# Decay-gated rotary attention with gated output norm and feed-forward block

A Trainium2 kernel in raw Bass, and a series of changes to it. Each change is traced through the code, then its result is given.

Each engine runs its own hand-synchronised program; in the attention part every engine loops over the eight key/value heads `g`, and all but the sync engine, which issues the loads, walk one shared list, `PLAN`. The tensor engine makes rotary projections, scores, outputs and transposes in PSUM banks. The scalar engine splits weights into high parts, swaps rotary halves and evaluates the decay exponentials; the pool engine writes the low parts and sine products, and the vector engine combines products and adds into `x`. Order between engines comes from semaphores, most of them `Signal` objects, where `now(g, k)` means count `k` of this pass and `last(g, k)` count `k` of the pass before, which a starting credit meets in pass 0. Most rings have two slots or one, so a refill waits for the reader of the slot's earlier contents.

## The inputs

The reference program's inputs, by name, type and shape:

~~~text
L0_attn_hidden_states: float32 [4, 256, 512]
L0_attn_Wq: float32 [4096, 512]
L0_attn_Wk: float32 [1024, 512]
L0_attn_Wv: float32 [1024, 512]
L0_attn_Wo: float32 [512, 4096]
L0_attn_Wg: float32 [4096, 512]
L0_attn_Win: float32 [32, 512]
L0_attn_dt_bias: float32 [32]
L0_attn_A_log_bias: float32 [32]
L0_attn_gnorm_w: float32 [128]
L0_ffn_w_gate: float32 [1376, 512]
L0_ffn_w_up: float32 [1376, 512]
L0_ffn_w_down: float32 [512, 1376]
~~~

## The kernel

This version passes the check below. Parts that the changes do not touch are left out, as marked.

~~~python
from contextlib import ExitStack
import concourse.bass as bass
from concourse import mybir
from concourse.bass import ds
P = 128
B, L, HID = 4, 256, 512
H, KVH, D = 32, 8, 128
REP = H // KVH
FF = 1376
TOK = B * L
NT = TOK // P
KT = HID // P
FT = -(-FF // P)
FP = FT * P
HALF = 512
NH2 = TOK // HALF
EPS = 1e-5
BIG = 1e30
ALU = mybir.AluOpType
ACT = mybir.ActivationFunctionType
F32, F32R, F16 = mybir.dt.float32, mybir.dt.float32r, mybir.dt.float16
AX = mybir.AxisListType.X
X_SCALE = 2048.0
INNER = 2.0 ** -3
class Signal:
    def __init__(self, ctx, nc, name, per=1, credit=False):
        self.sem, self.per, self.credit = ctx.enter_context(nc.semaphore(name)), per, credit
    def start(self, eng):
        if self.credit:
            eng.sem_inc(self.sem, self.per)
    def now(self, g, k):
        return (g + int(self.credit)) * self.per + k
    def last(self, g, k):
        assert self.credit and k >= 1
        return g * self.per + k
class Norm:
    def __init__(self, ctx, nc, tag, x, ident, hi, lo, scale):
        sb = lambda n, s, d=F32: ctx.enter_context(nc.sbuf_tensor(f"{n}_{tag}", s, d))
# ... lines 39 to 46 left out
        sem = lambda n: ctx.enter_context(nc.semaphore(f"{n}_{tag}"))
# ... lines 48 to 50 left out
    def pool(self, eng):
        eng.memset(self.eps[:, :], EPS).then_inc(self.consts, 1)
        eng.memset(self.power[:, :], -0.5).then_inc(self.consts, 1)
        eng.wait_ge(self.consts, 2)
        eng.wait_ge(self.aggr, NT)
        eng.tensor_tensor(self.var[:, :], self.mv[:, :, 1], self.eps[:, :], ALU.add).then_inc(self.veps, 1)
        eng.wait_ge(self.veps, 1)
        eng.tensor_tensor(self.rstd[:, :], self.var[:, :], self.power[:, :], ALU.pow).then_inc(self.rstd_ready, 1)
    def vector_stats(self, eng, t):
        eng.bn_stats(self.parts[:, t, :], self.x[:, t, :]).then_inc(self.stat, 1)
        eng.wait_ge(self.stat, t + 1)
        eng.bn_aggr(self.mv[:, t, :], self.parts[:, t, :]).then_inc(self.aggr, 1)
    def vector_norm(self, eng):
        eng.wait_ge(self.aggr, NT)
        eng.wait_ge(self.rstd_ready, 1)
        for t in range(NT):
            eng.tensor_scalar(self.xn[:, t, :], self.x[:, t, :], self.mv[:, t, 0:1], self.rstd[:, t:t + 1],
                              ALU.subtract, ALU.mult).then_inc(self.xn_ready, 1)
    def vector_lo(self, eng, banks):
        for t in range(NT):
            eng.wait_ge(self.hi_done, t + 1)
            hi = self.hi[:, :, t * P:(t + 1) * P]
            eng.scalar_tensor_tensor(out=self.lo[:, :, t * P:(t + 1) * P],
                                     in0=banks[t % 2][:, :].rearrange("p (k n) -> p k n", k=KT), scalar=self.scale,
                                     in1=hi.bitcast(F32) if hi.dtype == F32R else hi,
                                     op0=ALU.mult, op1=ALU.subtract).then_inc(self.lo_done, 1)
    def scalar_hi(self, eng, banks):
        for t in range(NT):
            eng.wait_ge(self.t_ready, t + 1)
            eng.activation(self.hi[:, :, t * P:(t + 1) * P], banks[t % 2][:, :].rearrange("p (k n) -> p k n", k=KT),
                           ACT.Copy, scale=self.scale).then_inc(self.hi_done, 1)
    def tensor(self, eng, banks):
        for t in range(NT):
            eng.wait_ge(self.xn_ready, t + 1)
            if t >= 2:
                eng.wait_ge(self.lo_done, t - 1)
            for k in range(KT):
                last = eng.transpose(banks[t % 2][:, k * P:(k + 1) * P], self.xn[:, t, k * P:(k + 1) * P],
                                     self.ident[:, :])
            last.then_inc(self.t_ready, 1)
def feed_forward(nc, tag, first, x, out_scale, ident, ones, const_in, x_in, weights, ternary, out):
    with ExitStack() as ctx:
        sb = lambda n, s, d=F32: ctx.enter_context(nc.sbuf_tensor(f"{n}_{tag}", s, d))
        sem = lambda n: ctx.enter_context(nc.semaphore(f"{n}_{tag}"))
        sig = lambda n, per: Signal(ctx, nc, f"{n}_{tag}", per, credit=True)
        bank = lambda n: ctx.enter_context(nc.psum_tensor(f"{n}_{tag}", [P, HALF], F32))
# ... lines 97 to 113 left out
        NQ = 4
        CH = KT * FP // NQ
        N_W = FF * HID
# ... lines 117 to 147 left out
        def _(pool):
            norm.pool(pool)
            if first:
                for m in (1, 2):
                    pool.wait_ge(thresh, 2 * (m + 1))
                    for c in range(NQ):
                        pool.tensor_scalar(flat(q[m])[:, c * CH:(c + 1) * CH], raw[m][:, c * CH:(c + 1) * CH],
                                           below[:, m:m + 1], None, ALU.is_lt).then_inc(neg_done[m], 1)
# ... lines 156 to 286 left out
def attention_inputs(nc, x, ident, ones, x_hi, x_lo, stats, tri_in, w_v_in, w_in_in, dt_bias_in, a_log_in,
                     v_dram, g_dram):
    with ExitStack() as ctx:
        sb = lambda n, s, d=F32: ctx.enter_context(nc.sbuf_tensor(n, s, d))
        sem = lambda n: ctx.enter_context(nc.semaphore(n))
        bank = lambda n: ctx.enter_context(nc.psum_tensor(n, [P, HALF], F32))
# ... lines 293 to 301 left out
        pre, mag, e, u, ln_u, d, rest, ru, corr, pos, a, g, G = map(
            wide, "pre mag expo one_plus ln_u back rest recip corr pos a_exp g cum".split())
        norm = Norm(ctx, nc, "attn", x, ident, x_hi, x_lo, 1.0)
        t_bank = [bank("at0"), bank("at1")]
# ... lines 306 to 308 left out
        cleared = sem("win_cleared")
        split_hi, split_lo = sem("split_hi"), sem("split_lo")
        pre_ready, pre_copied, nat_ready, step = sem("pre_ready"), sem("pre_copied"), sem("nat_ready"), sem("dt_step")
        act_step = sem("dt_act_step")
        cum_ready, cum_copied, gt_ready, gt_copied = sem("cum_ready"), sem("cum_copied"), sem("gt_ready"), \
# ... lines 314 to 333 left out
        def _(pool):
            for m in (win_hi, win_lo):
                pool.memset(m[:, :, :].bitcast(F32), 0.0).then_inc(cleared, 1)
            norm.pool(pool)
            pool.wait_ge(split_hi, 1)
            pool.wait_ge(cleared, 2)
            pool.tensor_tensor(win_lo[:, :, 0:H], win_raw[:, :, :], win_hi[:, :, 0:H].bitcast(F32),
                               ALU.subtract).then_inc(split_lo, 1)
            for k in range(KT):
                pool.wait_ge(split_hi, k + 2)
                pool.tensor_tensor(wv_lo[:, k, :], wv_raw[:, k, :], wv_hi[:, k, :].bitcast(F32),
                                   ALU.subtract).then_inc(split_lo, 1)
        @block.scalar
        def _(act):
            act.wait_ge(loaded["win"], 16)
            act.wait_ge(cleared, 2)
            act.activation(win_hi[:, :, 0:H], win_raw[:, :, :], ACT.Copy).then_inc(split_hi, 1)
            act.wait_ge(loaded["wv"], 16)
            for k in range(KT):
                act.activation(wv_hi[:, k, :], wv_raw[:, k, :], ACT.Copy).then_inc(split_hi, 1)
            norm.scalar_hi(act, t_bank)
            act.wait_ge(loaded["bias"], 16)
# ... lines 356 to 359 left out
            def v_copy(n):
                t, s = n // 2, n % 2
                act.wait_ge(v_ready, n + 1)
                act.activation(v[:, t, s * HALF:(s + 1) * HALF], v_bank[n % 2][:, :], ACT.Copy).then_inc(v_copied, 1)
            act.wait_ge(step, 1)
            act.activation(mag[:, :], pre[:, :], ACT.Abs).then_inc(act_step, 1)
            act.wait_ge(act_step, 1)
            act.activation(e[:, :], mag[:, :], ACT.Exp, scale=-1.0).then_inc(act_step, 1)
            act.wait_ge(loaded["alog"], 16)
            act.activation(a[:, :], a_log[:, :], ACT.Exp).then_inc(act_step, 1)
            act.wait_ge(step, 2)
            act.activation(ln_u[:, :], u[:, :], ACT.Ln).then_inc(act_step, 1)
            v_copy(0)
# ... lines 373 to 383 left out
        def _(dve):
# ... lines 385 to 389 left out
            def own(ins):
                done[0] += 1
                ins.then_inc(step, 1)
                dve.wait_ge(step, done[0])
            dve.wait_ge(nat_ready, 1)
            own(dve.tensor_copy(pre[:, :], b[2][:, 0:NT * H]))
# ... lines 396 to 414 left out
        def _(pe):
            norm.tensor(pe, t_bank)
            pe.wait_ge(norm.lo_done, NT)
            pe.wait_ge(split_hi, 1)
            pe.wait_ge(split_lo, 1)
            for s in range(2):
                cols = slice(s * HALF, (s + 1) * HALF)
                for k in range(KT):
                    for n, (w, xs) in enumerate(((win_hi, x_hi), (win_hi, x_lo), (win_lo, x_hi))):
                        last = pe.matmul(b[s][:, :], w[:, k, :], xs[:, k, cols], start=k + n == 0,
                                         stop=k == KT - 1 and n == 2)
                last.then_inc(pre_ready, 1)
            pe.wait_ge(pre_copied, 2)
            for t in range(NT):
                last = pe.transpose(b[2][:, t * H:(t + 1) * H], pre_t[:, t * P:(t + 1) * P], ident[0:H, 0:H])
            last.then_inc(nat_ready, 1)
            def project_v(n):
                t, s = n // 2, n % 2
                if n >= 2:
                    pe.wait_ge(v_copied, n - 1)
                for k in range(KT):
                    for m, (xs, w) in enumerate(((x_hi, wv_hi), (x_lo, wv_hi), (x_hi, wv_lo))):
                        last = pe.matmul(v_bank[n % 2][:, :], xs[:, k, t * P:(t + 1) * P],
                                         w[:, k, s * HALF:(s + 1) * HALF], start=k + m == 0,
                                         stop=k == KT - 1 and m == 2)
                last.then_inc(v_ready, 1)
            pe.wait_ge(split_hi, 1 + KT)
            pe.wait_ge(split_lo, 1 + KT)
            project_v(0)
            project_v(1)
            pe.wait_ge(loaded["tri"], 16)
            pe.wait_ge(step, 9)
            pe.matmul(b[0][:, 0:NT * H], tri[:, :], g[:, :], start=True, stop=True).then_inc(cum_ready, 1)
            pe.matmul(b[1][:, 0:NT * H], ones[:, :], g[:, :], start=True, stop=True).then_inc(cum_ready, 1)
            project_v(2)
            pe.wait_ge(cum_copied, 1)
            for s in range(2):
                for t in range(4):
                    tt = 4 * s + t
                    last = pe.transpose(b[2 + s][0:H, t * P:(t + 1) * P], G[:, tt * H:(tt + 1) * H], ident[:, :])
                last.then_inc(gt_ready, 1)
            for n in range(3, 2 * NT):
                project_v(n)
PLAN = [(step[0], int(step[1])) for step in (
    "W0 W1 K0 K1 Q0 Q1 Q2 W2 Q3 E0 Q4 Q5 Q6 E1 Q7 G0 G1 S0 W3 G2 Y0 S1 G3 Y1 E2 T0 G4 O0 Y2 T1 S2 G5 Y3 E3 T2 O1 G6 "
    "Y4 T3 S3 G7 Y5 T4 O2 Y6 T5 O3 Y7 T6 O4 O5 T7 O6 O7").split()]
NR = 2 + 2 * REP
SHARED = [p for p in PLAN if p[0] in "GO"]
BLOCKS = ((0, 0), (0, 1), (1, 1))
def attention(nc, x, ident, x_hi, x_lo, stats, w_q_in, w_k_in, w_g_in, w_o_in, table_in, gnorm_in, v_dram, g_dram):
    with ExitStack() as ctx:
        sb = lambda n, s, d=F32: ctx.enter_context(nc.sbuf_tensor(n, s, d))
        sem = lambda n: ctx.enter_context(nc.semaphore(n))
        sig = lambda n, per: Signal(ctx, nc, n, per, credit=True)
        bank = lambda n: ctx.enter_context(nc.psum_tensor(n, [P, HALF], F32))
        cos, sin, mask = sb("cos", [P, HALF]), sb("sin_signed", [P, HALF]), sb("causal_mask", [P, HALF])
        gnorm, eps4, power = sb("gnorm", [P, 1]), sb("eps4", [P, REP]), sb("neg_half", [P, REP])
        raw_k, raw_g = sb("raw_k", [P, KT, D]), sb("raw_g", [P, KT, HALF])
        raw_qo = sb("raw_qo", [P, KT, HALF])
        w = {n: (sb(f"w{n}_hi", [P, KT, D if n == "k" else HALF], F32R),
                 sb(f"w{n}_lo", [P, KT, D if n == "k" else HALF], F32R)) for n in "kqgo"}
        raw = {"k": raw_k, "q": raw_qo, "g": raw_g, "o": raw_qo}
        k_t, q_t = sb("k_t", [P, TOK]), sb("q_t", [P, REP, TOK])
        v = sb("v", [P, NT, D])
        g_rows = sb("g_rows", [P, 2, REP, L])
        g_masked = sb("g_masked", [P, REP, P])
        prob = sb("prob", [P, 2, len(BLOCKS), REP, P])
        rot_a, rot_b = sb("rot_cos", [P, 2, HALF]), sb("rot_sin", [P, 2, HALF])
        z = sb("z", [P, 4, REP, D])
        z_hi, z_lo = sb("z_t_hi", [P, 2, REP, P], F32R), sb("z_t_lo", [P, 2, REP, P], F32R)
        junk = sb("squares", [P, REP, D], F16)
        sumsq, sum_eps, rinv = sb("sumsq", [P, NT, REP]), sb("sum_eps", [P, NT, REP]), sb("rinv", [P, NT, REP])
        head = sb("head_stats", [P, 2 * NT + B, REP])
        rot_bank, mul_bank, s_bank = [bank("r0"), bank("r1")], [bank("j0"), bank("j1")], [bank("s0"), bank("s1")]
        y_bank, z_bank = bank("y"), bank("zt")
        table_loaded, consts_ready = sem("table_loaded"), sem("attn_consts")
        ld_k, ld_g, ld_v = (Signal(ctx, nc, f"load_{n}", 16) for n in "kgv")
        ld_qo = Signal(ctx, nc, "load_qo", 32)
        ld_rows = [Signal(ctx, nc, f"load_rows{n}", 32) for n in range(2)]
        hi_done, lo_done = sig("w_hi_done", 4), sig("w_lo_done", 4)
        rot_ready, cos_done, swap_done = sig("rot_ready", NR), sig("cos_done", NR), sig("swap_done", NR)
        sin_done, rot_done = sig("sin_done", NR), sig("rot_done", NR)
        mul_ready = sig("mul_ready", len(SHARED))
        tanh_done, silu_done, x_added = sig("tanh_done", NT), sig("silu_done", NT), sig("x_added", NT)
# ... lines 499 to 503 left out
        head_copied = sig("head_copied", 1)
        def used(sg, g, n, ring):
            return sg.now(g, n - ring + 1) if n >= ring else sg.last(g, sg.per + n - ring + 1)
        def mul_at(what, t):
            return SHARED.index((what, t))
        block = ctx.enter_context(nc.Block())
        @block.sync
        def _(sp):
            for n, m in enumerate((cos, sin, mask)):
                sp.dma_start(m[:, :], table_in[:, n, :]).then_inc(table_loaded, 16)
            sp.dma_start(gnorm[:, :], gnorm_in).then_inc(table_loaded, 16)
            with sp.Fori(0, KVH) as g:
                pick = lambda a: a[ds(g, 1), :, :, :].rearrange("a p k n -> (a p) k n")
                sp.wait_ge(lo_done.sem, lo_done.last(g, 1))
                sp.dma_start(raw_k[:, :, :], pick(w_k_in)).then_inc(ld_k.sem, 16)
                sp.wait_ge(lo_done.sem, lo_done.last(g, 4))
                sp.dma_start(raw_qo[:, :, :], pick(w_q_in)).then_inc(ld_qo.sem, 16)
                sp.dma_start(raw_g[:, :, :], pick(w_g_in)).then_inc(ld_g.sem, 16)
                sp.wait_ge(lo_done.sem, lo_done.now(g, 2))
                sp.dma_start(raw_qo[:, :, :], pick(w_o_in)).then_inc(ld_qo.sem, 16)
                sp.wait_ge(y_ready.sem, y_ready.last(g, NT))
                sp.dma_start(v[:, :, :], pick(v_dram)).then_inc(ld_v.sem, 16)
                for b in range(B):
                    sp.wait_ge(decay_done.sem, decay_done.now(g, 3 * (b - 1)) if b >= 2 else
                               decay_done.last(g, 3 * (B + b - 1)))
                    sp.dma_start(g_rows[:, b % 2, :, :],
                                 g_dram[ds(g * REP, REP), b * L:(b + 1) * L].partition_broadcast(P)
                                 ).then_inc(ld_rows[b % 2].sem, 16)
        @block.gpsimd
        def _(pool):
            for sg in (lo_done, sin_done, mask_done, eps_done, rinv_done):
                sg.start(pool)
            pool.memset(eps4[:, :], 4 * EPS).then_inc(consts_ready, 1)
            pool.memset(power[:, :], -0.5).then_inc(consts_ready, 1)
            pool.wait_ge(consts_ready, 2)
            pool.wait_ge(table_loaded, 64)
            with pool.Fori(0, KVH) as g:
                def split_lo(n):
                    name = "kqgo"[n]
                    pool.wait_ge(hi_done.sem, hi_done.now(g, n + 1))
                    pool.tensor_tensor(w[name][1][:, :, :], raw[name][:, :, :], w[name][0][:, :, :].bitcast(F32),
                                       ALU.subtract).then_inc(lo_done.sem, 1)
                for what, n in PLAN:
                    if what == "W":
                        split_lo(n)
                    elif what in "KQ":
                        r = n if what == "K" else 2 + n
                        pool.wait_ge(swap_done.sem, swap_done.now(g, r + 1))
                        pool.tensor_tensor(rot_b[:, r % 2, :], rot_b[:, r % 2, :], sin[:, :],
                                           ALU.mult).then_inc(sin_done.sem, 1)
                    elif what == "E":
                        rows = g_rows[:, n % 2, :, :]
                        causal = mask[:, :].rearrange("p (h i) -> p h i", h=REP)
                        pool.wait_ge(ld_rows[n % 2].sem, ld_rows[n % 2].now(g, 16 * (n // 2 + 1)))
                        if n >= 1:
                            pool.wait_ge(decay_done.sem, decay_done.now(g, 3 * n))
                        else:
                            pool.wait_ge(decay_done.sem, decay_done.last(g, 3 * B))
                        pool.tensor_tensor(g_masked[:, :, :], rows[:, :, P:L], causal, ALU.add).then_inc(mask_done.sem, 1)
                        pool.tensor_tensor(rows[:, :, 0:P], rows[:, :, 0:P], causal, ALU.add).then_inc(mask_done.sem, 1)
                    elif what == "Y":
                        pool.wait_ge(square_done.sem, square_done.now(g, n + 1))
                        pool.tensor_tensor(sum_eps[:, n, :], sumsq[:, n, :], eps4[:, :], ALU.add).then_inc(eps_done.sem, 1)
                        pool.wait_ge(eps_done.sem, eps_done.now(g, n + 1))
                        pool.tensor_tensor(rinv[:, n, :], sum_eps[:, n, :], power[:, :], ALU.pow).then_inc(rinv_done.sem, 1)
        @block.scalar
        def _(act):
            for sg in (hi_done, swap_done, tanh_done, decay_done, square_done, zhi_done):
                sg.start(act)
            act.wait_ge(table_loaded, 64)
            with act.Fori(0, KVH) as g:
                def split_hi(n):
                    name = "kqgo"[n]
                    loaded, count = ((ld_k, 16), (ld_qo, 16), (ld_g, 16), (ld_qo, 32))[n]
                    act.wait_ge(loaded.sem, loaded.now(g, count))
                    user, k = ((rot_ready, 2), (rot_ready, NR), (mul_ready, mul_at("G", NT - 1) + 1),
                               (mul_ready, len(SHARED)))[n]
                    act.wait_ge(user.sem, user.last(g, k))
                    act.activation(w[name][0][:, :, :], raw[name][:, :, :], ACT.Copy).then_inc(hi_done.sem, 1)
                for what, n in PLAN:
                    if what == "W":
                        split_hi(n)
                    elif what in "KQ":
                        r = n if what == "K" else 2 + n
                        act.wait_ge(rot_ready.sem, rot_ready.now(g, r + 1))
                        act.wait_ge(rot_done.sem, used(rot_done, g, r, 2))
                        act.activation(rot_b[0:64, r % 2, :], rot_bank[r % 2][64:128, :], ACT.Copy)
                        act.activation(rot_b[64:128, r % 2, :], rot_bank[r % 2][0:64, :],
                                       ACT.Copy).then_inc(swap_done.sem, 1)
                    elif what == "E":
                        act.wait_ge(head_copied.sem, head_copied.now(g, 1))
                        act.wait_ge(y_ready.sem, used(y_ready, g, 2 * n + 1, 4))
                        act.wait_ge(mask_done.sem, mask_done.now(g, 2 * n + 2))
                        for m, (kc, qc) in enumerate(BLOCKS):
                            for h in range(REP):
                                if m == 0:
                                    rows, bias = g_rows[:, n % 2, h, 0:P], head[:, NT + 2 * n, h:h + 1]
                                elif m == 1:
                                    rows, bias = g_rows[:, n % 2, h, P:L], head[:, 2 * NT + n, h:h + 1]
                                else:
                                    rows, bias = g_masked[:, h, :], head[:, NT + 2 * n + 1, h:h + 1]
                                last = act.activation(prob[:, n % 2, m, h, :], rows, ACT.Exp, bias=bias)
                            last.then_inc(decay_done.sem, 1)
                    elif what == "G":
                        m = mul_at("G", n)
                        act.wait_ge(mul_ready.sem, mul_ready.now(g, m + 1))
                        act.wait_ge(zt_ready.sem, used(zt_ready, g, n, 4))
                        act.activation(z[:, n % 4, :, :].rearrange("p h e -> p (h e)"), mul_bank[m % 2][:, :], ACT.Tanh,
                                       scale=0.5).then_inc(tanh_done.sem, 1)
                    elif what == "Y":
                        act.wait_ge(y_ready.sem, y_ready.now(g, n + 1))
                        act.wait_ge(square_done.sem, used(square_done, g, n, 1))
                        for h in range(REP):
                            last = act.activation(junk[:, h, :], y_bank[:, h * D:(h + 1) * D], ACT.Square,
                                                  scale=(4.0 / D) ** 0.5, accum_out=sumsq[:, n, h:h + 1])
                        last.then_inc(square_done.sem, 1)
                    elif what == "T":
                        act.wait_ge(zt_ready.sem, zt_ready.now(g, n + 1))
                        o = mul_at("O", (n - 2) % NT) + 1
                        act.wait_ge(mul_ready.sem, mul_ready.now(g, o) if n >= 2 else mul_ready.last(g, o))
                        act.activation(z_hi[:, n % 2, :, :].rearrange("p h i -> p (h i)"), z_bank[:, :], ACT.Copy,
                                       scale=gnorm[:, 0:1]).then_inc(zhi_done.sem, 1)
        @block.vector
        def _(dve):
            for sg in (cos_done, rot_done, silu_done, prob_done, z_done, zlo_done, x_added, head_copied):
                sg.start(dve)
            dve.wait_ge(table_loaded, 64)
            with dve.Fori(0, KVH) as g:
                dve.wait_ge(decay_done.sem, decay_done.last(g, 3 * B))
                dve.wait_ge(prob_done.sem, prob_done.last(g, 3 * B))
                dve.tensor_copy(head[:, :, :], stats[:, :, ds(g * REP, REP)]).then_inc(head_copied.sem, 1)
                dve.wait_ge(score_ready.sem, score_ready.last(g, 3 * B))
                def rotate(r):
                    dve.wait_ge(sin_done.sem, sin_done.now(g, r + 1))
                    dve.wait_ge(cos_done.sem, cos_done.now(g, r + 1))
                    if r < 2:
                        dst = k_t[:, r * HALF:(r + 1) * HALF]
                    else:
                        s, h = (r - 2) // REP, (r - 2) % REP
                        dst = q_t[:, h, s * HALF:(s + 1) * HALF]
                    dve.tensor_tensor(dst, rot_a[:, r % 2, :], rot_b[:, r % 2, :], ALU.add).then_inc(rot_done.sem, 1)
                for what, n in PLAN:
                    if what in "KQ":
                        r = n if what == "K" else 2 + n
                        dve.wait_ge(swap_done.sem, swap_done.now(g, r + 1))
                        dve.wait_ge(rot_done.sem, used(rot_done, g, r, 2))
                        dve.tensor_tensor(rot_a[:, r % 2, :], rot_bank[r % 2][:, :], cos[:, :],
                                          ALU.mult).then_inc(cos_done.sem, 1)
                        if r >= 1:
                            rotate(r - 1)
                        if r == NR - 1:
                            rotate(r)
                    elif what == "S":
                        dve.wait_ge(head_copied.sem, head_copied.now(g, 1))
                        for m, (kc, qc) in enumerate(BLOCKS):
                            i = 3 * n + m
                            dve.wait_ge(score_ready.sem, score_ready.now(g, i + 1))
                            dve.wait_ge(decay_done.sem, decay_done.now(g, i + 1))
                            for h in range(REP):
                                p = prob[:, n % 2, m, h, :]
                                last = dve.scalar_tensor_tensor(out=p, in0=s_bank[i % 2][:, h * P:(h + 1) * P],
                                                                scalar=head[:, 2 * n + kc, h:h + 1], in1=p,
                                                                op0=ALU.mult, op1=ALU.mult)
                            last.then_inc(prob_done.sem, 1)
                    elif what == "G":
                        m = mul_at("G", n)
                        zt = z[:, n % 4, :, :].rearrange("p h e -> p (h e)")
                        dve.wait_ge(tanh_done.sem, tanh_done.now(g, n + 1))
                        dve.scalar_tensor_tensor(out=zt, in0=zt, scalar=1.0, in1=mul_bank[m % 2][:, :],
                                                 op0=ALU.add, op1=ALU.mult).then_inc(silu_done.sem, 1)
                    elif what == "Y":
                        dve.wait_ge(rinv_done.sem, rinv_done.now(g, n + 1))
                        dve.wait_ge(silu_done.sem, silu_done.now(g, n + 1))
                        for h in range(REP):
                            zt = z[:, n % 4, h, :]
                            last = dve.scalar_tensor_tensor(out=zt, in0=y_bank[:, h * D:(h + 1) * D],
                                                            scalar=rinv[:, n, h:h + 1], in1=zt,
                                                            op0=ALU.mult, op1=ALU.mult)
                        last.then_inc(z_done.sem, 1)
                    elif what == "T":
                        dve.wait_ge(zhi_done.sem, zhi_done.now(g, n + 1))
                        dve.scalar_tensor_tensor(out=z_lo[:, n % 2, :, :].rearrange("p h i -> p (h i)"),
                                                 in0=z_bank[:, :], scalar=gnorm[:, 0:1],
                                                 in1=z_hi[:, n % 2, :, :].rearrange("p h i -> p (h i)").bitcast(F32),
                                                 op0=ALU.mult, op1=ALU.subtract).then_inc(zlo_done.sem, 1)
                    elif what == "O":
                        m = mul_at("O", n)
                        dve.wait_ge(mul_ready.sem, mul_ready.now(g, m + 1))
                        dve.wait_ge(x_added.sem, x_added.last(g, n + 1))
                        dve.tensor_tensor(x[:, n, :], mul_bank[m % 2][:, :], x[:, n, :], ALU.add).then_inc(x_added.sem, 1)
        @block.tensor
        def _(pe):
            for sg in (rot_ready, mul_ready, score_ready, y_ready, zt_ready):
                sg.start(pe)
            def three_pass(out, a, b, k_range):
                for k in k_range:
                    for n, (i, j) in enumerate(((0, 0), (0, 1), (1, 0))):
                        last = pe.matmul(out, a(k)[i], b(k)[j], start=k == k_range[0] and n == 0,
                                         stop=k == k_range[-1] and n == 2)
                return last
            with pe.Fori(0, KVH) as g:
                def split_ready(n):
                    pe.wait_ge(hi_done.sem, hi_done.now(g, n + 1))
                    pe.wait_ge(lo_done.sem, lo_done.now(g, n + 1))
                def mul_free(m):
                    what, t = SHARED[(m - 2) % len(SHARED)]
                    sg = silu_done if what == "G" else x_added
                    pe.wait_ge(sg.sem, sg.now(g, t + 1) if m >= 2 else sg.last(g, t + 1))
                for what, n in PLAN:
                    if what in "KQ":
                        if n == 0:
                            split_ready("KQ".index(what))
                        r = n if what == "K" else 2 + n
                        pe.wait_ge(cos_done.sem, used(cos_done, g, r, 2))
                        s, h = (n, 0) if what == "K" else (n // REP, n % REP)
                        wt, cols = w[what.lower()], slice(s * HALF, (s + 1) * HALF)
                        three_pass(rot_bank[r % 2][:, :],
                                   lambda k: [m[:, k, h * D:(h + 1) * D] for m in wt],
                                   lambda k: (x_hi[:, k, cols], x_lo[:, k, cols]),
                                   range(KT)).then_inc(rot_ready.sem, 1)
                    elif what == "G":
                        if n == 0:
                            split_ready(2)
                        m = mul_at("G", n)
                        mul_free(m)
                        rows = slice(n * P, (n + 1) * P)
                        three_pass(mul_bank[m % 2][:, :], lambda k: (x_hi[:, k, rows], x_lo[:, k, rows]),
                                   lambda k: [a[:, k, :] for a in w["g"]], range(KT)).then_inc(mul_ready.sem, 1)
                    elif what == "S":
                        pe.wait_ge(rot_done.sem, rot_done.now(g, 2 + REP * (n // 2 + 1)))
                        for m, (kc, qc) in enumerate(BLOCKS):
                            i = 3 * n + m
                            pe.wait_ge(prob_done.sem, used(prob_done, g, i, 2))
                            kt, qt = 2 * n + kc, 2 * n + qc
                            pe.matmul(s_bank[i % 2][:, :], k_t[:, kt * P:(kt + 1) * P],
                                      q_t[:, :, qt * P:(qt + 1) * P], start=True,
                                      stop=True).then_inc(score_ready.sem, 1)
                    elif what == "Y":
                        b, qc = n // 2, n % 2
                        if n == 0:
                            pe.wait_ge(ld_v.sem, ld_v.now(g, 16))
                        pe.wait_ge(prob_done.sem, prob_done.now(g, 3 * b + (3 if qc else 1)))
                        pe.wait_ge(z_done.sem, used(z_done, g, n, 1))
                        mine = [(m, kc) for m, (kc, c) in enumerate(BLOCKS) if c == qc]
                        for h in range(REP):
                            for m, kc in mine:
                                last = pe.matmul(y_bank[:, h * D:(h + 1) * D], prob[:, b % 2, m, h, :],
                                                 v[:, 2 * b + kc, :], start=m == mine[0][0], stop=m == mine[-1][0])
                        last.then_inc(y_ready.sem, 1)
                    elif what == "T":
                        pe.wait_ge(z_done.sem, z_done.now(g, n + 1))
                        pe.wait_ge(zlo_done.sem, used(zlo_done, g, n, 1))
                        for h in range(REP):
                            last = pe.transpose(z_bank[:, h * P:(h + 1) * P], z[:, n % 4, h, :], ident[:, :])
                        last.then_inc(zt_ready.sem, 1)
                    elif what == "O":
                        if n == 0:
                            split_ready(3)
# ... lines 762 to 767 left out
def build(nc, args, out):
    (x_in, w_q, w_k, w_v, w_g, w_o, w_in, dt_bias, a_log, gnorm, w_gate, w_up, w_down, squares, tables) = args
    with ExitStack() as ctx:
        sb = lambda n, s, d=F32: ctx.enter_context(nc.sbuf_tensor(n, s, d))
        x = sb("x", [P, NT, HID])
        ident, ones, out_scale = sb("ident", [P, P]), sb("ones", [P, P]), sb("out_scale", [P, 1])
        ternary = [nc.dram_tensor(f"ternary{m}", [P, KT * FP], F16, kind="Internal").ap() for m in range(3)]
        v_dram = nc.dram_tensor("v_by_head", [KVH, P, NT, D], F32, kind="Internal").ap()
        g_dram = nc.dram_tensor("g_rows_dram", [H, TOK], F32, kind="Internal").ap()
# ... lines 777 to 779 left out
        with ExitStack() as inner:
            sbi = lambda n, s, d=F32: inner.enter_context(nc.sbuf_tensor(n, s, d))
# ... lines 782 to 787 left out
def kernel(L0_attn_hidden_states, L0_attn_Wq, L0_attn_Wk, L0_attn_Wv, L0_attn_Wo, L0_attn_Wg, L0_attn_Win,
# ... lines 789 to 804 left out
    cos = np.tile(np.concatenate([np.cos(ang), np.cos(ang)], 1).T, (1, HALF // L))
    sin = np.tile(np.concatenate([-np.sin(ang), np.sin(ang)], 1).T, (1, HALF // L))
    mask = np.tile(np.where(i[:, None] <= i[None, :], 0.0, -BIG), (1, REP))
    tables = np.stack([cos, sin, mask], 1).astype(np.float32)
    ins = {
# ... lines 810 to 812 left out
        "dt_bias": a(L0_attn_dt_bias).reshape(H, 1), "a_log": np.tile(a(L0_attn_A_log_bias), NT),
# ... lines 814 to 818 left out
    for name, v in ins.items():
        arrays[f"in_{name}"] = np.ascontiguousarray(v)
        args.append(nc.dram_tensor(f"in_{name}", arrays[f"in_{name}"].shape, mybir.dt.from_np(arrays[f"in_{name}"].dtype),
                                   kind="ExternalInput").ap())
    out = nc.dram_tensor("out", (TOK, HID), F32, kind="ExternalOutput").ap()
# ... lines 824 to 827 left out
~~~

## The check

Each version is built for the chip and then run in the instruction-level simulator with its race detector on. The run must end, and the outputs must be finite and agree with the reference within bounds. A version can fail by a data race (a PSUM bank conflict among them), a semaphore race, a deadlock, NaN or inf, wrong values, a read of memory that it has not written, or a refusal by the build. The simulator fills memory that was never written with NaN and refuses most reads of bytes that still belong to an earlier tile.

## Change 1, to the kernel above

~~~diff
--- before.py
+++ after.py
@@ -455,9 +455,10 @@
                 last.then_inc(gt_ready, 1)
             for n in range(3, 2 * NT):
                 project_v(n)
-PLAN = [(step[0], int(step[1])) for step in (
-    "W0 W1 K0 K1 Q0 Q1 Q2 W2 Q3 E0 Q4 Q5 Q6 E1 Q7 G0 G1 S0 W3 G2 Y0 S1 G3 Y1 E2 T0 G4 O0 Y2 T1 S2 G5 Y3 E3 T2 O1 G6 "
-    "Y4 T3 S3 G7 Y5 T4 O2 Y6 T5 O3 Y7 T6 O4 O5 T7 O6 O7").split()]
+PLAN = [("K", 0), ("K", 1)] + [("Q", n) for n in range(7)] + [("E", 0), ("Q", 7)] + [
+    (s[0], int(s[1])) for s in (
+        "S0 E1 G0 G1 Y0 G2 S1 Y1 G3 E2 T0 Y2 G4 S2 T1 Y3 G5 E3 T2 O0 Y4 G6 S3 T3 O1 Y5 G7 T4 O2 Y6 O3 T5 Y7 "
+        "O4 T6 O5 T7 O6 O7").split()]
 NR = 2 + 2 * REP
 SHARED = [p for p in PLAN if p[0] in "GO"]
 BLOCKS = ((0, 0), (0, 1), (1, 1))
@@ -543,14 +544,18 @@
                     pool.wait_ge(hi_done.sem, hi_done.now(g, n + 1))
                     pool.tensor_tensor(w[name][1][:, :, :], raw[name][:, :, :], w[name][0][:, :, :].bitcast(F32),
                                        ALU.subtract).then_inc(lo_done.sem, 1)
+                split_lo(0)
+                split_lo(1)
                 for what, n in PLAN:
-                    if what == "W":
-                        split_lo(n)
-                    elif what in "KQ":
+                    if what in "KQ":
                         r = n if what == "K" else 2 + n
                         pool.wait_ge(swap_done.sem, swap_done.now(g, r + 1))
                         pool.tensor_tensor(rot_b[:, r % 2, :], rot_b[:, r % 2, :], sin[:, :],
                                            ALU.mult).then_inc(sin_done.sem, 1)
+                        if r == 3:
+                            split_lo(2)
+                        if r == 6:
+                            split_lo(3)
                     elif what == "E":
                         rows = g_rows[:, n % 2, :, :]
                         causal = mask[:, :].rearrange("p (h i) -> p h i", h=REP)
@@ -580,16 +585,20 @@
                                (mul_ready, len(SHARED)))[n]
                     act.wait_ge(user.sem, user.last(g, k))
                     act.activation(w[name][0][:, :, :], raw[name][:, :, :], ACT.Copy).then_inc(hi_done.sem, 1)
+                split_hi(0)
+                split_hi(1)
                 for what, n in PLAN:
-                    if what == "W":
-                        split_hi(n)
-                    elif what in "KQ":
+                    if what in "KQ":
                         r = n if what == "K" else 2 + n
                         act.wait_ge(rot_ready.sem, rot_ready.now(g, r + 1))
                         act.wait_ge(rot_done.sem, used(rot_done, g, r, 2))
                         act.activation(rot_b[0:64, r % 2, :], rot_bank[r % 2][64:128, :], ACT.Copy)
                         act.activation(rot_b[64:128, r % 2, :], rot_bank[r % 2][0:64, :],
                                        ACT.Copy).then_inc(swap_done.sem, 1)
+                        if r == 3:
+                            split_hi(2)
+                        if r == 6:
+                            split_hi(3)
                     elif what == "E":
                         act.wait_ge(head_copied.sem, head_copied.now(g, 1))
                         act.wait_ge(y_ready.sem, used(y_ready, g, 2 * n + 1, 4))
@@ -645,7 +654,7 @@
                 for what, n in PLAN:
                     if what in "KQ":
                         r = n if what == "K" else 2 + n
-                        dve.wait_ge(swap_done.sem, swap_done.now(g, r + 1))
+                        dve.wait_ge(rot_ready.sem, rot_ready.now(g, r + 1))
                         dve.wait_ge(rot_done.sem, used(rot_done, g, r, 2))
                         dve.tensor_tensor(rot_a[:, r % 2, :], rot_bank[r % 2][:, :], cos[:, :],
                                           ALU.mult).then_inc(cos_done.sem, 1)
@@ -715,6 +724,7 @@
                             split_ready("KQ".index(what))
                         r = n if what == "K" else 2 + n
                         pe.wait_ge(cos_done.sem, used(cos_done, g, r, 2))
+                        pe.wait_ge(swap_done.sem, used(swap_done, g, r, 2))
                         s, h = (n, 0) if what == "K" else (n // REP, n % REP)
                         wt, cols = w[what.lower()], slice(s * HALF, (s + 1) * HALF)
                         three_pass(rot_bank[r % 2][:, :],
~~~

The change reorders `PLAN`, moves the weight splits out of its W steps, makes the vector engine's cosine multiply wait on `rot_ready` instead of `swap_done`, and adds a `swap_done` wait on the tensor engine. Two things are to be checked: whether the scalar and vector reads of one `rot_bank` are free to run unordered, and whether every wait in the new `PLAN` order can be met.

At K0 the scalar copies wait on `rot_ready.now(g, r + 1)` and `used(rot_done, g, r, 2)`; the vector multiply now waits on the same two counts. With r = 0 one `rot_ready` increment releases both. The first copy reads `rot_bank[r % 2][64:128, :]`, the second `[0:64, :]`, and the multiply reads all 128 partitions of that 2 KiB bank. `swap_done` rides on the second copy, and the multiply no longer waits on it. `rotate`, which reaches it through `sin_done`, first runs at r = 1. The tensor engine's added wait holds back only the bank's next write. The Trainium skill's PSUM page forbids two engines in one bank and 32-partition quadrant at once, two reads included, and says colliding reads return wrong data.

The new `PLAN` order leaves its waits reachable: E2 and E3 need `y_ready` counts 2 and 4, and Y1 and Y3 precede them. G4 to G7 need T0 to T3, all earlier. The fault is the unordered pair of reads on `rot_bank[0]` in K0.

Verdict: it fails with a data race.

Result: the version failed with a data race.

~~~text
PsumBankConflict: PSUM bank conflict (core 0): DVE READ(r0) and the earlier Activation READ(r0) both use PSUM bank 0, partitions 64-95, and nothing orders them: the earlier instruction is Activation instruction #105 and engine DVE is only synchronized with Activation instructions through #103. Two engines may not access one 2048-byte PSUM bank within the same 32-partition quadrant at the same time, reads included and whether or not their bytes overlap (here partitions 64-127 on Activation and 0-127 on DVE): the bank is one single-ported RAM per partition and the hardware does not arbitrate. On trn2 the NEFF runs to completion and NRT reports TRAINIUM_NC_ERROR_TYPE_PSUM_COLLISION (NRT_EXEC_COMPLETED_WITH_ERR, code 1004), a colliding read can return corrupted data and a colliding Activation or DVE write is mostly dropped; measured for every pairing of a PE write, an Activation read or write and a DVE read or write in one block, clean across quadrants and across banks. Order the two with a semaphore wait, or put them on different banks. (neuron-cc's scheduler fences such pairs, in a pass concourse does not run; Tile serializes the accesses to each PSUM bank.)
[cut]
~~~

## Change 2, to the kernel above

~~~diff
--- before.py
+++ after.py
@@ -455,9 +455,10 @@
                 last.then_inc(gt_ready, 1)
             for n in range(3, 2 * NT):
                 project_v(n)
-PLAN = [(step[0], int(step[1])) for step in (
-    "W0 W1 K0 K1 Q0 Q1 Q2 W2 Q3 E0 Q4 Q5 Q6 E1 Q7 G0 G1 S0 W3 G2 Y0 S1 G3 Y1 E2 T0 G4 O0 Y2 T1 S2 G5 Y3 E3 T2 O1 G6 "
-    "Y4 T3 S3 G7 Y5 T4 O2 Y6 T5 O3 Y7 T6 O4 O5 T7 O6 O7").split()]
+PLAN = [("K", 0), ("K", 1)] + [("Q", n) for n in range(7)] + [("E", 0), ("Q", 7)] + [
+    (s[0], int(s[1])) for s in (
+        "S0 E1 G0 G1 Y0 G2 S1 Y1 G3 E2 T0 Y2 G4 S2 T1 Y3 G5 E3 T2 O0 Y4 G6 S3 T3 O1 Y5 G7 T4 O2 Y6 O3 T5 Y7 "
+        "O4 T6 O5 T7 O6 O7").split()]
 NR = 2 + 2 * REP
 SHARED = [p for p in PLAN if p[0] in "GO"]
 BLOCKS = ((0, 0), (0, 1), (1, 1))
@@ -543,14 +544,18 @@
                     pool.wait_ge(hi_done.sem, hi_done.now(g, n + 1))
                     pool.tensor_tensor(w[name][1][:, :, :], raw[name][:, :, :], w[name][0][:, :, :].bitcast(F32),
                                        ALU.subtract).then_inc(lo_done.sem, 1)
+                split_lo(0)
+                split_lo(1)
                 for what, n in PLAN:
-                    if what == "W":
-                        split_lo(n)
-                    elif what in "KQ":
+                    if what in "KQ":
                         r = n if what == "K" else 2 + n
                         pool.wait_ge(swap_done.sem, swap_done.now(g, r + 1))
                         pool.tensor_tensor(rot_b[:, r % 2, :], rot_b[:, r % 2, :], sin[:, :],
                                            ALU.mult).then_inc(sin_done.sem, 1)
+                        if r == 3:
+                            split_lo(2)
+                        if r == 6:
+                            split_lo(3)
                     elif what == "E":
                         rows = g_rows[:, n % 2, :, :]
                         causal = mask[:, :].rearrange("p (h i) -> p h i", h=REP)
@@ -580,16 +585,20 @@
                                (mul_ready, len(SHARED)))[n]
                     act.wait_ge(user.sem, user.last(g, k))
                     act.activation(w[name][0][:, :, :], raw[name][:, :, :], ACT.Copy).then_inc(hi_done.sem, 1)
+                split_hi(0)
+                split_hi(1)
                 for what, n in PLAN:
-                    if what == "W":
-                        split_hi(n)
-                    elif what in "KQ":
+                    if what in "KQ":
                         r = n if what == "K" else 2 + n
                         act.wait_ge(rot_ready.sem, rot_ready.now(g, r + 1))
                         act.wait_ge(rot_done.sem, used(rot_done, g, r, 2))
                         act.activation(rot_b[0:64, r % 2, :], rot_bank[r % 2][64:128, :], ACT.Copy)
                         act.activation(rot_b[64:128, r % 2, :], rot_bank[r % 2][0:64, :],
                                        ACT.Copy).then_inc(swap_done.sem, 1)
+                        if r == 3:
+                            split_hi(2)
+                        if r == 6:
+                            split_hi(3)
                     elif what == "E":
                         act.wait_ge(head_copied.sem, head_copied.now(g, 1))
                         act.wait_ge(y_ready.sem, used(y_ready, g, 2 * n + 1, 4))
@@ -715,6 +724,7 @@
                             split_ready("KQ".index(what))
                         r = n if what == "K" else 2 + n
                         pe.wait_ge(cos_done.sem, used(cos_done, g, r, 2))
+                        pe.wait_ge(swap_done.sem, used(swap_done, g, r, 2))
                         s, h = (n, 0) if what == "K" else (n // REP, n % REP)
                         wt, cols = w[what.lower()], slice(s * HALF, (s + 1) * HALF)
                         three_pass(rot_bank[r % 2][:, :],
~~~

The change reorders `PLAN`, replaces its W steps with split calls before the loop and at `r == 3` and `r == 6`, and adds a `swap_done` wait before the tensor engine refills `rot_bank`. Two things are to be checked: whether every wait in the new `PLAN` order can be met by the other engines, and whether `raw_qo` holds the right weights at each of its splits.

All four compute engines walk the new `PLAN`. E2 and E3 need `y_ready` counts 2 and 4; Y1 and Y3 come earlier. S0 and S1 need `rot_done` 6, S2 and S3 need 10, and Q7 precedes all four. G4 to G7 need T0 to T3, and each Y follows its G and its S. Only the scalar T2, T3 and T4 await a later step, `mul_ready` 7, 9 and 11 from O0, O1 and O2. The tensor engine's T waits only on `z_done` and the preceding `zlo_done`, so it moves on; `mul_free` names G4, O0 and O1 for those products, all earlier steps. The added `swap_done` wait concerns swap r - 2. Every wait can be met.

`raw_qo` receives the query weights, counted at `ld_qo` 16, which `split_hi(1)` awaits. The output weights load after `lo_done.now(g, 2)`; `split_lo(1)` gives that count before the loop, after `hi_done` 2. `split_hi(3)` awaits 32. The next query load needs `lo_done.last(g, 4)`, after `split_lo(3)`. Each split reads its own weights.

Verdict: it passes the check.

Result: the version passed the check.

## Change 3, on top of change 2

~~~diff
--- before.py
+++ after.py
@@ -455,10 +455,9 @@
                 last.then_inc(gt_ready, 1)
             for n in range(3, 2 * NT):
                 project_v(n)
-PLAN = [("K", 0), ("K", 1)] + [("Q", n) for n in range(7)] + [("E", 0), ("Q", 7)] + [
-    (s[0], int(s[1])) for s in (
-        "S0 E1 G0 G1 Y0 G2 S1 Y1 G3 E2 T0 Y2 G4 S2 T1 Y3 G5 E3 T2 O0 Y4 G6 S3 T3 O1 Y5 G7 T4 O2 Y6 O3 T5 Y7 "
-        "O4 T6 O5 T7 O6 O7").split()]
+PLAN = [(step[0], int(step[1])) for step in (
+    "W0 W1 K0 K1 Q0 Q1 Q2 W2 Q3 E0 Q4 Q5 Q6 E1 Q7 G0 G1 S0 W3 G2 Y0 S1 G3 Y1 E2 T0 G4 O0 Y2 T1 S2 G5 Y3 E3 T2 O1 G6 "
+    "Y4 T3 S3 G7 Y5 T4 O2 Y6 T5 O3 Y7 T6 O4 O5 T7 O6 O7").split()]
 NR = 2 + 2 * REP
 SHARED = [p for p in PLAN if p[0] in "GO"]
 BLOCKS = ((0, 0), (0, 1), (1, 1))
@@ -724,7 +723,6 @@
                             split_ready("KQ".index(what))
                         r = n if what == "K" else 2 + n
                         pe.wait_ge(cos_done.sem, used(cos_done, g, r, 2))
-                        pe.wait_ge(swap_done.sem, used(swap_done, g, r, 2))
                         s, h = (n, 0) if what == "K" else (n // REP, n % REP)
                         wt, cols = w[what.lower()], slice(s * HALF, (s + 1) * HALF)
                         three_pass(rot_bank[r % 2][:, :],
~~~

The change restores the `PLAN` string with W steps, keeps the split calls outside those steps, and removes the tensor engine's `swap_done` wait before it refills `rot_bank`. Two things are to be checked: whether the `cos_done` wait alone implies that the scalar copies out of `rot_bank` are finished, and whether each weight is split exactly once per pass with the W steps in `PLAN`.

For r >= 2 the tensor engine waits for `cos_done.now(g, r - 1)`, the multiply of r - 2 from the same bank. That multiply itself waits on `swap_done.now(g, r + 1)` for its own r, and `swap_done` rides on the second scalar copy, which follows the first in ScalarE's strict FIFO queue, as the Trainium skill's PSUM page describes it. For r = 0 and 1 the wait is count 9 or 10 of the previous pass, the multiplies of r = 8 and 9. So `cos_done` carries the copies' completion, and the removed wait added no ordering.

W0 to W3 now stand in `PLAN`, but the pool and scalar chains begin at `if what in "KQ":` and hold no W branch; neither do the vector and tensor chains. Splits 0 and 1 run before the loop, 2 at r = 3 (Q1) and 3 at r = 6 (Q4), each once, which gives four increments of `hi_done` and of `lo_done`. `split_hi(3)` needs `ld_qo` 32, whose load needs only `lo_done` 2 from before the loop. G0 and O0 come after both splits.

Verdict: it passes the check.

Result: the version passed the check.

## Change 4, to the kernel above

~~~diff
--- before.py
+++ after.py
@@ -551,6 +551,10 @@
                         pool.wait_ge(swap_done.sem, swap_done.now(g, r + 1))
                         pool.tensor_tensor(rot_b[:, r % 2, :], rot_b[:, r % 2, :], sin[:, :],
                                            ALU.mult).then_inc(sin_done.sem, 1)
+                        if r == 3:
+                            split_lo(2)
+                        if r == 6:
+                            split_lo(3)
                     elif what == "E":
                         rows = g_rows[:, n % 2, :, :]
                         causal = mask[:, :].rearrange("p (h i) -> p h i", h=REP)
~~~

The change adds calls of `split_lo(2)` and `split_lo(3)` after the sine multiplies at `r == 3` and `r == 6` on the pool engine, beside the W steps of `PLAN`. Two things are to be checked: whether the increments of `lo_done` in each pass match its `per` of 4, and whether the scalar engine can reach the `hi_done` count each added call awaits without later pool work.

`lo_done` is `sig("w_lo_done", 4)`. In a full pass the pool engine would increment it at W0, W1, r = 3, W2, r = 6 and W3: six against four, with count 4 coming from a repeated `split_lo(2)`.

The call at r = 3 awaits `hi_done` 3 from the scalar W2, after Q2. Q2's copies need `rot_done` 3, which rests on the sine of r = 2, already done, so this call is released. The call at r = 6 awaits `hi_done` 4 from the scalar W3, behind E1; E1 awaits `mask_done` 4 from the pool's E1, which stands behind that call. This circle would deadlock, but W2 precedes Q4.

At W2 the pool engine calls `split_lo(2)` again; both calls write `w["g"][1]`. `hi_done` 3 is already met, and the sine of Q2 between them waits on `swap_done` 5, which rests neither on the first call nor on anything after it. No pool wait uses `lo_done`, so the two writes are unordered. Their values are equal and would not harm a chip; the circle would hang it.

Verdict: it fails with a data race.

Result: the version failed with a data race.

~~~text
RaceCondition: Single-core race (core 0)
WRITE(wg_lo) without proper synchronization with prior op WRITE(wg_lo) which is Pool instruction #37, but this WRITE is only synchronized with Pool instructions through #35.
Prior Instruction I-1435 :  PL TensorTensor wait:S[w_hi_done]>=R[Pool_tmp_1432] out=[dt.float32r@wg_lo_set:[[2048, 128], [1, 2048]]] in=[dt.float32@raw_g_set:[[2048, 128], [1, 2048]], dt.float32@wg_hi_set:[[2048, 128], [1, 2048]]] op=AluOpType.subtract  update:S[w_lo_done]++1
Current Instruction I-1441 :  PL TensorTensor wait:S[w_hi_done]>=R[Pool_tmp_1432] out=[dt.float32r@wg_lo_set:[[2048, 128], [1, 2048]]] in=[dt.float32@raw_g_set:[[2048, 128], [1, 2048]], dt.float32@wg_hi_set:[[2048, 128], [1, 2048]]] op=AluOpType.subtract  update:S[w_lo_done]++1
~~~
